# A change to a kernel

A Trainium2 kernel in raw Bass. Each change is traced through the code before it is run; then its result is given, and at the end why.

## The inputs

The reference program's inputs, by name, type and shape:

~~~text
x: float32 [2, 1024, 256]
cond_1024: float32 [2, 256]
L0_cond_weight: float32 [1, 256, 256, 1]
L0_ffn_weight: float32 [256, 256]
L0_ffn_aux_weight1: float32 [256, 256]
L0_ffn_aux_weight2: float32 [256, 256]
L0_ffn_bias: float32 [256]
L1_cond_Wq1: float32 [256, 256]
L1_cond_bq1: float32 [256]
L1_cond_Wq2: float32 [256, 256]
L1_cond_bq2: float32 [256]
L1_cond_Wk1: float32 [256, 256]
L1_cond_bk1: float32 [256]
L1_cond_Wk2: float32 [256, 256]
L1_cond_bk2: float32 [256]
L1_cond_Wv: float32 [512, 256]
L1_cond_bv: float32 [256]
L1_cond_alpha: float32 []
L1_ffn_clip_x: float32 [1]
L1_ffn_clip_down: float32 [1]
L1_ffn_w_gate: float32 [704, 256]
L1_ffn_w_up: float32 [704, 256]
L1_ffn_w_down: float32 [256, 704]
~~~

## The kernel

This version passes the check below. Parts that the changes do not touch are left out, as marked.

~~~python
import math
import struct
from contextlib import ExitStack
import concourse.bass as bass
from concourse import mybir
P = 128
B, L, D, I = 2, 1024, 256, 704
DC = D // P
NQ = L // D
TOK = B * L
NT = TOK // P
TPB = L // P
HALF = 512
NH = TOK // HALF
NG = NH
QP = 256
NP = TOK // QP
PPB = L // QP
IF = I // P
IREST = I - IF * P
IC = IF + 1
QMAX = 127.0
MAGIC = 1.5 * 2.0 ** 23
MIX_SCALE = 1.0 / math.sqrt(D)
ATT_SCALE = 1.0 / math.sqrt(D)
F32 = mybir.dt.float32
F32R = mybir.dt.float32r
BF16 = mybir.dt.bfloat16
I8 = mybir.dt.int8
ALU = mybir.AluOpType
ACT = mybir.ActivationFunctionType
X_AXIS = mybir.AxisListType.X
TWO_BF16_ONES = struct.unpack("<f", struct.pack("<I", 0x3F803F80))[0]
assert 2 * IREST == P and DC == 2 and B == 2
def misc_schedule():
    after_scores = {}
    for g in range(1, NG):
        for c in range(DC):
            after_scores[2 * (g - 1) + c] = ("query", g, c)
    after_attend = {4: ("gate", 0), 5: ("gate", 1), 6: ("up", 0)}
    order = [after_scores[0], after_scores[1]]
    for g in range(2, NP):
        order.append(("out", g - 2))
        order += [t[g] for t in (after_scores, after_attend) if g in t]
    at_end = [("out", NP - 2), ("tile", 0), ("up", 1), ("tile", 1)]
    return after_scores, after_attend, at_end, order + at_end
def build_block(nc, x, xT, columns, mix_w, mix_wT, l0_wT, l0_a1, l0_a2, wq1, wq2, wq2T, bq2, wk1, wk2, wk2T, bk2,
                wv, w_gate, w_up, w_down, out):
    after_scores, after_attend, at_end, misc_order = misc_schedule()
    misc_at = {item: n for n, item in enumerate(misc_order)}
    def misc_reads(item):
        return sum(i[0] not in ("query",) for i in misc_order[:misc_at[item] + 1])
    units = [(i, tp * L) for tp in range(B) for i in range(IF)] + [(IF, 0)]
    NU = len(units)
    POOL_UNITS = [2, 4, 6, 8, 9]
    WARM0, WARM1 = 6, 5
    AHEAD = 1
    NMAX = NU - 2
    def units_upto(u, on_pool):
        return sum((v in POOL_UNITS) == on_pool for v in range(u + 1))
    def sums(u):
        return 2 * (u + 1)
    pieces = [(0, 0, "dve", "dve"), (0, 1, "act", "act"), (0, 2, "dve", "pool"), (0, 3, "dve", "pool"),
              (0, 4, "act", "act"), (0, IF, "dve", "dve"),
              (1, 0, "dve", "pool"), (1, 1, "act", "act"), (1, 2, "dve", "pool"), (1, 3, "dve", "pool"),
              (1, 4, "act", "act"), (1, IF, "dve", "pool"),
              (2, 0, "dve", "pool"), (2, 1, "act", "act"), (2, 2, "dve", "pool"), (2, 3, "dve", "pool"),
              (2, 4, "act", "act"),
              (3, 0, "dve", "pool"), (3, 1, "act", "act"), (3, 2, "dve", "pool"), (3, 3, "dve", "pool"),
              (3, 4, "act", "act")]
    def low_half_on(g, k):
        return "dve" if g == NP - 1 and k > 0 else "pool"
    def low_halves(g, k, engine):
        return sum(low_half_on(i, j) == engine for i in range(g + 1) for j in range(4) if (i, j) <= (g, k))
    def rounded_upto(piece, engine):
        return sum(q[2] == engine for q in pieces[:pieces.index(piece) + 1])
    def widened_upto(piece, engine):
        return sum(q[3] == engine for q in pieces[:pieces.index(piece) + 1])
    with ExitStack() as ctx:
        def sb(name, shape, dt, scope=ctx):
            return scope.enter_context(nc.sbuf_tensor(name, shape, dt))
        def sem(name):
            return ctx.enter_context(nc.semaphore(name))
        ident = sb("ident", [P, P], F32)
        identb = sb("identb", [P, P], BF16)
        ones = sb("ones", [P, P], F32)
        cols = sb("cols", [P, 19], F32)
# ... lines 88 to 91 left out
        VW = D + 2
# ... lines 93 to 96 left out
        gateT = sb("gateT", [P, DC, I], BF16)
        upT = sb("upT", [P, DC, I], BF16)
# ... lines 99 to 132 left out
        with ExitStack() as scope:
            wgn = sb("wgn", [P, IC, D], F32, scope)
            wun = sb("wun", [P, IC, D], F32, scope)
            wdn = sb("wdn", [P, DC, I], F32, scope)
            w8g = sb("w8g", [P, IC * D], BF16, scope)
        w8 = [w8g] + [wgn[:, k * IC // 2:(k + 1) * IC // 2, :].bitcast(BF16).rearrange("p a b -> p (a b)")
                      for k in range(2)]
        sb("hold_weights", [P, 2 * IC * D + DC * I + IC * D // 2], F32)
        with ExitStack() as scope:
            xh = sb("xh", [P, B, DC, NQ * D], F32R, scope)
# ... lines 143 to 160 left out
        with ExitStack() as scope:
            hid = sb("hid", [P, IF, TOK], F32, scope)
            hidr = sb("hidr", [P, L], F32, scope)
            hq = sb("hq", [P, IF, TOK], BF16, scope)
            hqr = sb("hqr", [P, L], BF16, scope)
            xq = sb("xq", [P, DC, TOK], BF16, scope)
            xi = sb("xi", [P, DC, TOK], I8, scope)
            hi8 = sb("hi8", [P, IF, TOK], I8, scope)
            hir = sb("hir", [P, L], I8, scope)
            sil = sb("sil", [P, 4, L], F32, scope)
            upc = sb("upc", [P, 2, L], F32, scope)
        ps = ctx.enter_context(nc.psum_tensor("ps", [P, 8, HALF], F32))
        MISC, MAXB = 7, 6
        own_bank = {("out", NP - 2): 2, ("tile", 0): 3, ("tile", 1): MAXB, ("up", 1): 4}
        down_bank = (5, 4)
        def o_bank(g, t):
            return t if g == NP - 1 else 4 + t
        def value_bank(v):
            return (6, 7, 4, 5)[v] if v < 4 else (5, 7, 4)[v % 3]
        def out_bank(n, c, s):
            return 0 if (n, c, s.start) == (NH - 1, DC - 1, D) else DC * n + c
        MIX_BANK = (6, 4)
        AMAX_BANK, HMAX_BANK, WARM_BANK = 1, 5, 7
        rrow = wvf[:, 0:B, :]
        bq2_row, bk2_row = on_s[:, 0, :], on_s[:, 1, :]
        junk_row = spread[:].bitcast(BF16)
# ... lines 187 to 197 left out
        def col(name, i=0, n=1):
            a = cs[name][0] + i
            return small[:, a:a + n]
        def flat(t):
            return t.rearrange("p a b -> p (a b)")
# ... lines 203 to 225 left out
        x1T_ready, x1h_ready, x1l_ready = sem("x1T_ready"), sem("x1h_ready"), sem("x1l_ready")
        q0_ps = sem("q0_ps")
        qh_ready, ql_ready = sem("qh_ready"), sem("ql_ready")
        v_ps, vh_ready, vl_ready = sem("v_ps"), sem("vh_ready"), sem("vl_ready")
        vxc_ready, rcol_ready = sem("vxc_ready"), sem("rcol_ready")
        rrow_ps, rrow_ready = sem("rrow_ps"), sem("rrow_ready")
        misc_ps, misc_used = sem("misc_ps"), sem("misc_used")
        s_ps, kmax_ready, kmaxT_ps = sem("s_ps"), sem("kmax_ready"), sem("kmaxT_ps")
        top_ready, top_ps, d_ready, p_ready = sem("top_ready"), sem("top_ps"), sem("d_ready"), sem("p_ready")
        pth_ready, ptl_ready = sem("pth_ready"), {e: sem(f"ptl_ready_{e}") for e in ("dve", "pool")}
        o_ps, o_ready, rank_ps = sem("o_ps"), sem("o_ready"), sem("rank_ps")
        sige_ready = sem("sige_ready")
        winv_ready, w8_ready = sem("winv_ready"), sem("w8_ready")
        pool_step, dve_step = sem("pool_step"), sem("dve_step")
        am_ready, amT_ps = sem("am_ready"), sem("amT_ps")
        scales_ready = sem("scales_ready")
        ix_ready, xi_dve, xi_act = sem("ix_ready"), sem("xi_dve"), sem("xi_act")
        xq_dve, xq_act, xq_pool = sem("xq_dve"), sem("xq_act"), sem("xq_pool")
        gate_ps, up_ps, sil_ready, upc_ready = sem("gate_ps"), sem("up_ps"), sem("sil_ready"), sem("upc_ready")
        hid_dve, hid_pool = sem("hid_dve"), sem("hid_pool")
        hm_ready, hmT_ps, ih_ready = sem("hm_ready"), sem("hmT_ps"), sem("ih_ready")
        downT_ps, downT_ready = sem("downT_ps"), sem("downT_ready")
        rounded = {e: sem(f"rounded_{e}") for e in ("dve", "act")}
        hq_ready = {e: sem(f"hq_ready_{e}") for e in ("dve", "act", "pool")}
        yT_ps, yT_ready, stored = sem("yT_ps"), sem("yT_ready"), sem("stored")
        def blocks(bank):
            return ps[:, bank, :].rearrange("p (c n) -> p c n", c=DC)
        def x_rows(b, c):
            return x[b].rearrange("(c p q) f -> c p (q f)", p=P, q=NQ)[c]
        def half(n):
            return slice((n % 2) * HALF, (n % 2 + 1) * HALF)
        def hidden(u):
            i, t = units[u]
            return hid[:, i, t:t + L] if i < IF else hidr[:]
        def queries(t, g, k):
            return t[:, 0, k, (g // 2) % 2 * HALF + g % 2 * QP:(g // 2) % 2 * HALF + (g % 2 + 1) * QP]
        def query_group(t, g, c):
            return t[:, 0, c, half(g)]
        def piece_of(full, short, piece):
            n, i = piece[:2]
            s = slice(n * HALF, (n + 1) * HALF)
            return full[:, i, s] if i < IF else short[:, s]
        def x_piece(t, n, c):
            return t[:, c, n * HALF:(n + 1) * HALF]
        def multiplied(u):
            pool_has_it = u in POOL_UNITS
            return hid_pool if pool_has_it else hid_dve, units_upto(u, pool_has_it) + (not pool_has_it)
        block = ctx.enter_context(nc.Block())
        @block.sync
        def _(sp):
            def two_tiles(w):
                return w.rearrange("(c p) n -> p c n", p=P)
# ... lines 278 to 288 left out
            def x_turned(n):
                sp.dma_start(xTs[:, n], xT[n].rearrange("c p t -> p c t")).then_inc(ld_xT[n], 16)
# ... lines 291 to 299 left out
            sp.dma_start(wk1s[:], two_tiles(wk1)).then_inc(ld_k1, 16)
            x_turned(2)
            sp.dma_start(wvf[:], wv.rearrange("(c p) n -> p c n", p=P)).then_inc(ld_v, 16)
            x_turned(3)
            sp.wait_ge(g_ps, 1)
            sp.wait_ge(vec_ps, 1)
            sp.wait_ge(uw_ready, 2 * DC)
            for w, wn in ((w_gate, wgn), (w_up, wun)):
                sp.dma_start(wn[:, 0:IF, :], w[0:IF * P, :].rearrange("(c p) n -> p c n", p=P)).then_inc(ld_ffn, 16)
                for side in range(2):
                    sp.dma_start(wn[side * IREST:(side + 1) * IREST, IF, :], w[IF * P:I, :]).then_inc(ld_ffn, 16)
            sp.dma_start(wdn[:], w_down.rearrange("(c p) n -> p c n", p=P)).then_inc(ld_ffn, 16)
            for n in range(NH - 1):
                for c in range(DC):
                    sp.wait_ge(yT_ready, n * DC + c + 1)
                    sp.dma_start(out[n, c], x1T[:, n, c, :]).then_inc(stored, 16)
            n = NH - 1
            sp.wait_ge(yT_ready, n * DC + 1)
            sp.dma_start(out[n, 0], x1T[:, n, 0, :]).then_inc(stored, 16)
            for k in range(2):
                s = slice(k * D, (k + 1) * D)
                sp.wait_ge(yT_ready, n * DC + 2 + k)
                sp.dma_start(out[n, 1, :, s], x1T[:, n, 1, s]).then_inc(stored, 16)
            sp.wait_ge(stored, 16 * (NH * DC + 1))
        @block.scalar
        def _(act):
            act.dma_start(cols[:], columns).then_inc(ld_cols, 16)
            act.wait_ge(ones_ready, 1)
            act.activation(col("junk"), ones[:, 0:1], ACT.Sqrt)
            def copy(dst, src, ready):
                act.activation(dst, src, ACT.Copy).then_inc(ready, 1)
            def row_norms():
                act.wait_ge(ld_mixT, 16)
                act.activation(flat(wsq), flat(wlT), ACT.Square).then_inc(wsq_ready, 1)
                act.wait_ge(s2_ready, 1)
                act.activation(col("rt", 0, 4), col("s2", 0, 4), ACT.Sqrt).then_inc(rt_ready, 1)
            def x0_hi(h, cs=range(DC)):
                for c in cs:
                    act.wait_ge(ld_x0[h][c], 16)
                    copy(xh[:, 0, c, half(h)], xn[:, 0, c, half(h)], xh_ready)
            def x1_hi(c):
                act.wait_ge(ld_x1[c], 16)
                copy(xh[:, 1, c, :], xn[:, 1, c, :], xh_ready)
            def mixT_hi(b):
                act.wait_ge(ld_cols, 16)
                for i in range(DC):
                    act.wait_ge(wT_ps, b * DC + i + 1)
                    act.activation(wTh[:, b, i, :], ps[:, MIX_BANK[b] + i, 0:D], ACT.Copy,
                                   scale=ycol[:, b * DC + i:b * DC + i + 1]).then_inc(wTh_ready, 1)
            def mixed_hi(n, cs=range(DC)):
                for c in cs:
                    act.wait_ge(ct_ps, n * DC + c + 1)
                    copy(cth[:, n % 2, c, :], ps[:, c, :], cth_ready)
            def layer0_out(n):
                for c in range(DC):
                    act.wait_ge(h_ps, n * DC + c + 1)
                    act.activation(x1T[:, n, c, :], ps[:, 2 + c, :], ACT.Tanh,
                                   bias=cols[:, C_BIAS + c:C_BIAS + c + 1]).then_inc(tanh_ready, 1)
                for c in range(DC):
                    act.wait_ge(x1T_ready, n * DC + c + 1)
                    copy(x1h[:, n // 2, c, half(n)], x1T[:, n, c, :], x1h_ready)
# ... lines 361 to 384 left out
            mixed_hi(3)
            def query_hi(g, c, src):
                act.activation(query_group(xh, g, c), src, ACT.Identity, bias=col("ucol", c)).then_inc(qh_ready, 1)
            layer0_out(2)
            act.wait_ge(za_ready, 3)
# ... lines 390 to 396 left out
            def value_hi(v, bank):
                copy(vh[:, v, 0:D], ps[:, bank, 0:D], vh_ready)
            def softmax(g, between={}):
                for k in range(4):
                    act.wait_ge(d_ready, 4 * g + k + 1)
                    act.activation(prob[:, 2 * k:2 * k + 2, :], prob[:, 2 * k:2 * k + 2, :], ACT.Exp,
                                   scale=ATT_SCALE).then_inc(p_ready, 1)
                    if k == 0 and g >= 2:
                        act.wait_ge(o_ps, 2 * (g - 1))
                    act.wait_ge(p_ready, 4 * g + k + 1)
                    copy(pth[g % 2][:, 2 * k:2 * k + 2, :], prob[:, 2 * k:2 * k + 2, :], pth_ready)
                    if k in between:
                        between[k]()
            def out_hi(item):
                act.wait_ge(misc_ps, misc_at[item] + 1)
                kind, n = item
                g, tiles = (n, 2) if kind == "out" else (NP - 1, 1)
                at_token = g * QP + (0 if kind == "out" else n * P)
                src = ps[:, own_bank.get(item, MISC), 0:tiles * D].rearrange("p (t c q) -> p t c q", t=tiles, c=DC)
                dst = outT[:, :, at_token:at_token + tiles * P].rearrange("p c (t q) -> p c t q", t=tiles)
                copy(dst, src.rearrange("p t c q -> p c t q"), misc_used)
            def extra_read(item):
                act.wait_ge(misc_ps, misc_at[item] + 1)
                if item[0] == "query":
                    query_hi(item[1], item[2], ps[:, MISC, :])
                elif item[0] in ("out", "tile"):
                    out_hi(item)
                else:
                    src = ps[:, own_bank.get(item, MISC), :].bitcast(BF16)
                    kind, c = item
                    act.activation((gateT if kind == "gate" else upT)[:, c, :], src[:, 0:I],
                                   ACT.Copy).then_inc(misc_used, 1)
            for v in range(NT):
                act.wait_ge(v_ps, v + 1)
                value_hi(v, value_bank(v))
            extra_read(after_scores[0])
            def rank_rows():
                act.wait_ge(rrow_ps, 1)
                copy(flat(rrow), ps[:, MISC, :], rrow_ready)
            softmax(0, {1: rank_rows})
            extra_read(after_scores[1])
            softmax(1)
            for g in range(2, NP):
                extra_read(("out", g - 2))
                if g in after_scores:
                    extra_read(after_scores[g])
                softmax(g, {2: lambda: extra_read(after_attend[g])} if g in after_attend else {})
            extra_read(at_end[0])
            act.activation(col("junk"), ones[:, 0:1], ACT.Silu)
            for item in at_end[1:]:
                extra_read(item)
            act.wait_ge(ix_ready, 1)
            act.wait_ge(misc_used, misc_reads(("tile", 1)))
            act.activation(x_piece(xi, 0, 1), x_piece(outT, 0, 1), ACT.Copy, scale=col("ix")).then_inc(xi_act, 1)
            act.wait_ge(xi_act, 1)
            copy(x_piece(xq, 0, 1), x_piece(xi, 0, 1), xq_act)
            act.wait_ge(xi_dve, 2)
            copy(x_piece(xq, 1, 0), x_piece(xi, 1, 0), xq_act)
            act.activation(x_piece(xi, 2, 0), x_piece(outT, 2, 0), ACT.Copy, scale=col("ix")).then_inc(xi_act, 1)
            act.wait_ge(scales_ready, 1)
            def silu(u, s=slice(0, L)):
                act.activation(sil[:, u % 4, s], flat(ps[:, 4 * (u % 2):4 * (u % 2) + 2, :])[:, s], ACT.Silu,
                               scale=gus[:, units[u][0]:units[u][0] + 1]).then_inc(sil_ready, 1)
            def up_copy(u):
                m, up_row = units_upto(u, True) - 1, IC + units[u][0]
                act.wait_ge(up_ps, sums(u))
                if m >= 2:
                    act.wait_ge(hid_pool, m - 1)
                act.activation(upc[:, m % 2, :], flat(ps[:, 4 * (u % 2) + 2:4 * (u % 2) + 4, :]), ACT.Copy,
                               scale=gus[:, up_row:up_row + 1]).then_inc(upc_ready, 1)
            for u in range(NU):
# ... lines 468 to 478 left out
            for c in range(DC):
                act.wait_ge(downT_ps, c + 1)
                copy(downT[:, :, c * P:(c + 1) * P],
                     ps[:, down_bank[c], :].bitcast(BF16)[:, 0:IC * P].rearrange("p (i n) -> p i n", i=IC), downT_ready)
            act.wait_ge(ih_ready, 1)
            for q in pieces:
                if q[2] == "act":
                    act.activation(piece_of(hi8, hir, q), piece_of(hid, hidr, q), ACT.Copy,
                                   scale=col("ih")).then_inc(rounded["act"], 1)
                if q[3] == "act":
# ... lines 489 to 491 left out
        def _(dve):
            steps = [0]
            def link(ins):
                steps[0] += 1
                ins.then_inc(dve_step, 1)
                dve.wait_ge(dve_step, steps[0])
            def low(dst, src, hi, ready):
                dve.tensor_tensor(dst, src, hi.bitcast(F32), ALU.subtract).then_inc(ready, 1)
            dve.memset(gateT[:, 0, 0:HALF].bitcast(F32), TWO_BF16_ONES).then_inc(warm_ready, 1)
            dve.memset(ones[:], 1.0).then_inc(ones_ready, 1)
            dve.wait_ge(ones_ready, 1)
# ... lines 503 to 517 left out
            def row_scales(b):
                for o in range(DC):
                    dve.tensor_scalar(diag[:, b, o, :], ident[:], col("dn", o * B + b), None,
                                      ALU.mult).then_inc(diag_ready, 1)
# ... lines 522 to 526 left out
            def mixT_lo(b):
                for i in range(DC):
                    dve.wait_ge(wTh_ready, b * DC + i + 1)
                    dve.scalar_tensor_tensor(out=wTl[:, b, i, :], in0=ps[:, MIX_BANK[b] + i, 0:D],
                                             scalar=ycol[:, b * DC + i:b * DC + i + 1], in1=wTh[:, b, i, :].bitcast(F32),
                                             op0=ALU.mult, op1=ALU.subtract).then_inc(wTl_ready, 1)
            mixT_lo(0)
            row_scales(1)
            def mixed_lo(n, cs=range(DC)):
                for c in cs:
                    dve.wait_ge(cth_ready, n * DC + c + 1)
                    low(ctl[:, n % 2, c, :], ps[:, c, :], cth[:, n % 2, c, :], ctl_ready)
            def layer0_add(n):
                dve.wait_ge(ld_xT[n], 16)
                for c in range(DC):
                    dve.wait_ge(tanh_ready, n * DC + c + 1)
                    t = x1T[:, n, c, :]
                    dve.scalar_tensor_tensor(out=t, in0=xTs[:, n, c, :], scalar=1.0, in1=t, op0=ALU.mult,
                                             op1=ALU.add, accum_out=col("xs", n * DC + c)).then_inc(x1T_ready, 1)
# ... lines 546 to 592 left out
            def broadcast_softmax():
                dve.wait_ge(ea_ready, B)
                link(dve.tensor_scalar(col("se", 0, 2), col("ea", 0, 2), float(L), None, ALU.mult))
                link(dve.reciprocal(col("re", 0, 2), col("se", 0, 2)))
                link(dve.tensor_tensor(col("re", 0, 2), col("re", 0, 2), col("ea", 0, 2), ALU.mult))
                link(dve.tensor_scalar(col("nap", 0, 2), col("re", 0, 2), scal[:, 0:1], -1.0, ALU.mult, ALU.mult))
                link(dve.tensor_scalar(col("coef", 0, 2), col("nap", 0, 2), float(L), 1.0, ALU.mult, ALU.add))
                dve.wait_ge(sige_ready, 1)
                link(dve.tensor_scalar(col("sg", 0, 2), col("ew", 0, 2), 1.0, None, ALU.add))
                link(dve.reciprocal(col("sg", 0, 2), col("sg", 0, 2)))
                link(dve.tensor_scalar(col("sg127", 0, 2), col("sg", 0, 2), 1.0 / QMAX, None, ALU.mult))
            def rank_one_vectors():
                xs = col("xs", 0, 8).rearrange("p (b h c) -> p b h c", b=B, h=2)
                link(dve.tensor_tensor(col("xsum", 0, 4).rearrange("p (b c) -> p b c", b=B), xs[:, :, 0, :],
                                       xs[:, :, 1, :], ALU.add))
                for b in range(B):
                    into = [col(v, 0, 4).rearrange("p (c b) -> p c b", b=B)[:, :, b] for v in ("vx", "vc")]
                    dve.tensor_scalar(into[0], col("xsum", b * DC, DC), col("nap", b), None,
                                      ALU.mult).then_inc(vxc_ready, 1)
                    dve.tensor_scalar(into[1], cols[:, C_COND + b * DC:C_COND + (b + 1) * DC], col("coef", b), None,
                                      ALU.mult).then_inc(vxc_ready, 1)
            def query_lo(g, c, src):
                dve.wait_ge(qh_ready, g * DC + c + 1)
                dve.scalar_tensor_tensor(out=query_group(xl, g, c), in0=src, scalar=col("ucol", c),
                                         in1=query_group(xh, g, c).bitcast(F32), op0=ALU.add,
                                         op1=ALU.subtract).then_inc(ql_ready, 1)
# ... lines 619 to 624 left out
            def value_lo(v, bank):
                dve.wait_ge(vh_ready, v + 1)
                dve.tensor_scalar(tcol[:, v:v + 1], ps[:, bank, D:D + 1], col("bb0"), None, ALU.add)
                low(vl[:, v, 0:D], ps[:, bank, 0:D], vh[:, v, 0:D], vl_ready)
            def key_max(g, h):
                dve.wait_ge(s_ps, 2 * g + h + 1)
                ins = dve.tensor_reduce(kmax[:, h, :], flat(ps[:, 2 * h:2 * h + 2, :]).rearrange("p (k q) -> p q k", k=4),
                                        X_AXIS, ALU.max)
                if h:
                    link(ins)
                    dve.tensor_tensor(kmax[:, 0, :], kmax[:, 0, :], kmax[:, 1, :], ALU.max).then_inc(kmax_ready, 1)
            def query_max(g):
                t = tcol[:, 2 * g:2 * g + 2]
                dve.wait_ge(kmaxT_ps, g + 1)
                link(dve.tensor_reduce(col("mx", 0, 2), ps[:, MAXB, 0:QP].rearrange("p (t k) -> p t k", t=2), X_AXIS,
                                       ALU.max))
                link(dve.tensor_tensor(col("m2", 0, 2), col("mx", 0, 2), t, ALU.add))
                dve.tensor_tensor(col("nb", 0, 2), col("m2", 0, 2), t, ALU.subtract).then_inc(top_ready, 1)
            def distances(g, between={}):
                dve.wait_ge(top_ps, g + 1)
                link(dve.tensor_copy(qmax, ps[:, MAXB, QP:2 * QP]))
                for k in range(4):
                    if g >= 1:
                        e = low_half_on(g - 1, k)
                        dve.wait_ge(ptl_ready[e], low_halves(g - 1, k, e))
                    dve.tensor_tensor(prob[:, 2 * k:2 * k + 2, :], ps[:, k, :].rearrange("p (k q) -> p k q", k=2),
                                      qmax.unsqueeze(1).broadcast_to([P, 2, QP]), ALU.subtract).then_inc(d_ready, 1)
                    if k in between:
                        between[k]()
            def prob_lo(g):
                for k in range(4):
                    if low_half_on(g, k) == "dve":
                        dve.wait_ge(pth_ready, 4 * g + k + 1)
                        low(ptl[:, g % 2, 2 * k:2 * k + 2, :], prob[:, 2 * k:2 * k + 2, :],
                            pth[g % 2][:, 2 * k:2 * k + 2, :], ptl_ready["dve"])
            def attention_out(g, tiles=(0, 1)):
# ... lines 661 to 667 left out
                for t in tiles:
                    dve.scalar_tensor_tensor(out=on_s[:, t, :], in0=ps[:, o_bank(g, t), 0:D], scalar=col("rl", t),
                                             in1=rrow[:, g // PPB, :], op0=ALU.mult,
                                             op1=ALU.add).then_inc(o_ready, 1)
                dve.wait_ge(o_ready, 2 * g + tiles[-1] + 1)
            def absolute_max(dst, src, axes):
                dve.tensor_reduce(dst, src, axes, ALU.max, apply_absolute_value=True).then_inc(am_ready, 1)
            def out_max(g):
                absolute_max(amax[:, g:g + 1], on_s, mybir.AxisListType.XY)
            def ffn_weight_scales(k, part):
                dve.wait_ge(ld_ffn, 16 * 7)
                wn, at_col, n = ((wgn, 0, IC // 2), (wun, IC, IC // 2), (wdn, 2 * IC, DC // 2))[k]
                s = slice(at_col + part * n, at_col + (part + 1) * n)
                link(dve.tensor_reduce(wmax[:, s], wn[:, part * n:(part + 1) * n, :], X_AXIS, ALU.max,
                                       apply_absolute_value=True))
                link(dve.tensor_scalar(wsc[:, s], wmax[:, s], 1.0 / QMAX, None, ALU.mult))
                dve.reciprocal(winv[:, s], wsc[:, s]).then_inc(winv_ready, 1)
            def extra_lo(item):
                dve.wait_ge(misc_ps, misc_at[item] + 1)
                query_lo(item[1], item[2], ps[:, MISC, :])
            def rank_one_columns():
                dve.wait_ge(rank_ps, 1)
                for c in range(DC):
                    dve.scalar_tensor_tensor(out=col("rcol", c * B, B), in0=col("coef", 0, 2),
                                             scalar=cols[:, C_BV + c:C_BV + c + 1],
                                             in1=ps[:, MISC, 2 * c:2 * c + 2],
                                             op0=ALU.mult, op1=ALU.add).then_inc(rcol_ready, 1)
# ... lines 695 to 722 left out
            prob_lo(NP - 1)
            dve.wait_ge(am_ready, NP - 1)
            dve.wait_ge(misc_ps, misc_at[("out", NP - 2)] + 1)
            absolute_max(on_x[:, 2 * D:2 * D + 1], amax[:, 0:NP - 1], X_AXIS)
            attention_out(NP - 1, (0,))
            absolute_max(on_x[:, 2 * D + 1:], on_s[:, 0, :], X_AXIS)
            attention_out(NP - 1, (1,))
            dve.wait_ge(am_ready, NP + 1)
            absolute_max(col("am"), on_x[:, D:], X_AXIS)
            dve.wait_ge(amT_ps, 1)
# ... lines 733 to 736 left out
            def x_round(n, c):
                dve.tensor_scalar(x_piece(xi, n, c), x_piece(outT, n, c), col("ix"), None,
                                  ALU.mult).then_inc(xi_dve, 1)
            dve.wait_ge(misc_used, misc_reads(("tile", 1)))
            def x_widen(n, c, count):
                dve.wait_ge(xi_dve, count)
                dve.tensor_copy(x_piece(xq, n, c), x_piece(xi, n, c)).then_inc(xq_dve, 1)
# ... lines 744 to 752 left out
            def multiply(u, s=slice(0, L)):
                i, k = units[u][0], u % 2
                dve.scalar_tensor_tensor(out=hidden(u)[:, s], in0=flat(ps[:, 4 * k + 2:4 * k + 4, :])[:, s],
                                         scalar=gus[:, IC + i:IC + i + 1], in1=sil[:, u % 4, s], op0=ALU.mult,
                                         op1=ALU.mult).then_inc(hid_dve, 1)
            maxima_taken = [0]
            def hidden_max(u, n=1):
                i, t = units[u]
                for v in range(u, u + n):
                    dve.wait_ge(*multiplied(v))
                m = maxima_taken[0]
                maxima_taken[0] += 1
                dve.tensor_reduce(hmax[:, m:m + 1], hidden(u) if n == 1 else hid[:, i:i + n, t:t + L],
                                  X_AXIS if n == 1 else mybir.AxisListType.XY, ALU.max,
                                  apply_absolute_value=True).then_inc(hm_ready, 1)
            def unit(u):
                dve.wait_ge(sil_ready, u + 2)
                dve.wait_ge(up_ps, sums(u))
                multiply(u)
# ... lines 772 to 797 left out
            def down_out(n, c, s=slice(0, HALF)):
                t = x1T[:, n, c, s]
                dve.scalar_tensor_tensor(out=t, in0=ps[:, out_bank(n, c, s), s], scalar=col("dsc", c), in1=t,
                                         op0=ALU.mult, op1=ALU.add).then_inc(yT_ready, 1)
            def widen(q):
                dve.wait_ge(rounded[q[2]], rounded_upto(q, q[2]))
                dve.tensor_copy(piece_of(hq, hqr, q), piece_of(hi8, hir, q)).then_inc(hq_ready["dve"], 1)
# ... lines 805 to 829 left out
        def _(pool):
# ... lines 831 to 834 left out
            pool.wait_ge(ident_ready, 1)
            pool.tensor_copy(identb[:], ident[:]).then_inc(ident_ready, 1)
            def x_lo(b, c, s, part):
                pool.wait_ge(xh_ready, part)
                pool.tensor_tensor(xl[:, b, c, s], xn[:, b, c, s], xh[:, b, c, s].bitcast(F32),
                                   ALU.subtract).then_inc(xl_pool, 1)
            steps = [0]
            def link(ins):
                steps[0] += 1
                ins.then_inc(pool_step, 1)
                pool.wait_ge(pool_step, steps[0])
            def x1_lo(n):
                for c in range(DC):
                    pool.wait_ge(x1h_ready, n * DC + c + 1)
                    pool.tensor_tensor(x1l[:, n // 2, c, half(n)], x1T[:, n, c, :],
                                       x1h[:, n // 2, c, half(n)].bitcast(F32), ALU.subtract).then_inc(x1l_ready, 1)
# ... lines 851 to 856 left out
            def ffn_weight(k, rows, n):
                wn = (wgn, wun, wdn)[k]
                pool.wait_ge(winv_ready, 2 * k + rows[0] // n + 1)
                if k == 1:
                    pool.wait_ge(w8_ready, IC)
                for i in rows:
                    j = k * IC + i
# ... lines 864 to 867 left out
                    pool.tensor_scalar(w8[k][:, i * width:(i + 1) * width], w, -MAGIC, 1.0, ALU.add,
                                       ALU.mult).then_inc(w8_ready, 1)
            def prob_lo(g):
                for k in range(4):
                    if low_half_on(g, k) == "pool":
                        pool.wait_ge(pth_ready, 4 * g + k + 1)
                        pool.tensor_tensor(ptl[:, g % 2, 2 * k:2 * k + 2, :], prob[:, 2 * k:2 * k + 2, :],
                                           pth[g % 2][:, 2 * k:2 * k + 2, :].bitcast(F32),
                                           ALU.subtract).then_inc(ptl_ready["pool"], 1)
# ... lines 877 to 883 left out
            def x_widen(n, c, rounded_by, count):
                pool.wait_ge(rounded_by, count)
                pool.tensor_copy(x_piece(xq, n, c), x_piece(xi, n, c)).then_inc(xq_pool, 1)
# ... lines 887 to 901 left out
        def _(pe):
            def square_mm(bank, aT, b):
                for m in range(DC):
                    for k in range(DC):
                        last = pe.matmul(ps[:, bank, m * D:(m + 1) * D], aT[:, k, m * P:(m + 1) * P], b[:, k, :],
                                         start=(k == 0), stop=(k == DC - 1))
                return last
            def keep_warm(bank, n):
                for _ in range(n):
                    pe.matmul(ps[:, bank, :], identb[:], gateT[:, 0, 0:HALF], start=True, stop=True)
            def three_passes(dst, operands, before=None):
                passes = [p for ah, al, bh, bl in operands for p in ((ah, bh), (ah, bl), (al, bh))]
                for n, (a, b) in enumerate(passes):
                    if before:
                        before(n)
                    last = pe.matmul(dst, a, b, start=(n == 0), stop=(n == len(passes) - 1))
                return last
# ... lines 919 to 936 left out
            def project(n):
                pe.wait_ge(ctl_ready, DC * (n + 1))
                if n == 0:
                    pe.wait_ge(ml_ready, 1)
                for c in range(DC):
                    if n >= 1:
                        pe.wait_ge(tanh_ready, (n - 1) * DC + c + 1)
                    three_passes(ps[:, 2 + c, :], [(mh[:, k, c * P:(c + 1) * P], ml[:, k, c * P:(c + 1) * P],
                                                    cth[:, n % 2, k, :], ctl[:, n % 2, k, :])
                                                   for k in range(DC)]).then_inc(h_ps, 1)
            def warm(n):
                for _ in range(n):
                    pe.matmul(ps[:, 0, :], gateT[:, 0, 0:P], gateT[:, 0, 0:HALF], start=True, stop=True)
            def scaled_T(b):
                pe.wait_ge(diag_ready, DC * (b + 1))
                for i in range(DC):
                    for o in range(DC):
                        last = pe.matmul(ps[:, MIX_BANK[b] + i, o * P:(o + 1) * P], wl[:, o, i * P:(i + 1) * P],
                                         diag[:, b, o, :], start=True, stop=True)
                    last.then_inc(wT_ps, 1)
            def cond_vectors(at_col, w):
                for m in range(DC):
                    for k in range(DC):
                        last = pe.matmul(ps[:, 7, at_col + 2 * m:at_col + 2 * m + 2], w[:, k, m * P:(m + 1) * P],
                                         ycol[:, k:k + DC + 1:DC], start=(k == 0), stop=(k == DC - 1))
                return last
            def query(g, c, bank):
                b = g // 2
                pe.wait_ge(x1l_ready, DC * (g + 1))
                return three_passes(ps[:, bank, :], [(gh[:, k, c * P:(c + 1) * P], gl[:, k, c * P:(c + 1) * P],
                                                      x1h[:, b, k, half(g)], x1l[:, b, k, half(g)])
                                                     for k in range(DC)])
# ... lines 969 to 1006 left out
            def value(v, bank):
                b, t = v // TPB, slice((v % TPB) * P, (v % TPB + 1) * P)
                if v % 4 == 0:
                    pe.wait_ge(x1l_ready, DC * (v // 4 + 1))
                return three_passes(ps[:, bank, 0:VW], [(x1h[:, b, k, t], x1l[:, b, k, t], wvh[:, k, :], wvl[:, k, :])
                                                        for k in range(DC)])
# ... lines 1013 to 1029 left out
            def key_max_T(g):
                pe.wait_ge(kmax_ready, g + 1)
                for t in range(2):
                    last = pe.transpose(ps[:, MAXB, t * P:(t + 1) * P], kmax[:, 0, t * P:(t + 1) * P], ident[:])
                last.then_inc(kmaxT_ps, 1)
            def spread_top(g):
                pe.wait_ge(top_ready, g + 1)
                for t in range(2):
                    last = pe.transpose(ps[:, MAXB, QP + t * P:QP + (t + 1) * P], col("nb", t).broadcast_to([P, P]),
                                        ident[:])
                last.then_inc(top_ps, 1)
            def attend(g, also=None):
                b = g // PPB
                if g == 0:
                    pe.wait_ge(vl_ready, NT)
                    pe.wait_ge(ones_ready, 3)
                for t in range(2):
                    if g >= 1:
                        pe.wait_ge(o_ready, 2 * (g - 1) + t + 1)
                    def before(n):
                        if t == 0 and n % 6 == 0:
                            e = low_half_on(g, n // 6)
                            pe.wait_ge(ptl_ready[e], low_halves(g, n // 6, e))
                        if also and (t, n) in also:
                            also[(t, n)]()
                    q = slice(t * P, (t + 1) * P)
                    three_passes(ps[:, 4 + t, 0:VW],
                                 [(pth[g % 2][:, k, q], ptl[:, g % 2, k, q], vh[:, b * TPB + k, :], vl[:, b * TPB + k, :])
                                  for k in range(TPB)], before).then_inc(o_ps, 1)
            def attend_last():
                g, b = NP - 1, B - 1
                def product(t, k, w, v, **ends):
                    return pe.matmul(ps[:, o_bank(g, t), 0:VW], w[:, k, t * P:(t + 1) * P], v[:, b * TPB + k, :],
                                     start=ends.get("start", False), stop=ends.get("stop", False))
                def high_halves(m, t):
                    for k in (2 * m, 2 * m + 1):
                        product(t, k, pth[g % 2], vh, start=(k == 0))
                        product(t, k, pth[g % 2], vl)
                def low_halves_of(m, t):
                    e = low_half_on(g, m)
                    pe.wait_ge(ptl_ready[e], low_halves(g, m, e))
                    for k in (2 * m, 2 * m + 1):
                        last = product(t, k, ptl[:, g % 2], vh, stop=(k == TPB - 1))
                    return last
                for m in range(3):
                    pe.wait_ge(pth_ready, 4 * g + m + 1)
                    if m == 0:
                        pe.wait_ge(d_ready, 4 * g + 2)
                    for t in range(2):
                        high_halves(m, t)
                    if m == 2:
                        do_extra(at_end[0])
                    if m >= 1:
                        for t in range(2):
                            low_halves_of(m - 1, t)
                pe.wait_ge(pth_ready, 4 * g + 4)
                for t in range(2):
                    high_halves(3, t)
                    low_halves_of(2, t)
                    low_halves_of(3, t).then_inc(o_ps, 1)
            def misc_turn(item):
                if misc_at[item] == 0:
                    pe.wait_ge(vl_ready, NT - 2)
                    return
                if misc_at[item] == 1:
                    pe.wait_ge(rrow_ready, 1)
                kind, *at_ = [i for i in misc_order[:misc_at[item]] if i not in own_bank][-1]
                if kind == "query":
                    pe.wait_ge(ql_ready, DC * at_[0] + at_[1] + 1)
                else:
                    pe.wait_ge(misc_used, misc_reads((kind, *at_)))
            def out_T(item):
                kind, n = item
                g, tiles = (n, (0, 1)) if kind == "out" else (NP - 1, (n,))
                pe.wait_ge(o_ready, 2 * g + tiles[-1] + 1)
                for m, t in enumerate(tiles):
                    for c in range(DC):
                        at_col = m * D + c * P
                        last = pe.transpose(ps[:, own_bank.get(item, MISC), at_col:at_col + P],
                                            on_s[:, t, c * P:(c + 1) * P], ident[:])
                return last
            def ffn_weight_T(kind, c):
                k = {"gate": 0, "up": 1}[kind]
                pe.wait_ge(w8_ready, (k + 1) * IC)
                dst = ps[:, own_bank.get((kind, c), MISC), :].bitcast(BF16)
                for i in range(IC):
                    m = P if i < IF else IREST
                    last = pe.transpose(dst[:, i * P:i * P + m], w8[k][0:m, i * D + c * P:i * D + (c + 1) * P],
                                        identb[0:m, 0:m])
                return last
            def down_weight_T(c):
                pe.wait_ge(w8_ready, 2 * IC + DC)
                dst = ps[:, down_bank[c], :].bitcast(BF16)
                for i in range(IF):
                    pe.transpose(dst[:, i * P:(i + 1) * P], w8[2][:, c * I + i * P:c * I + (i + 1) * P], identb[:])
                pe.transpose(dst[:, IF * P:IC * P], w8[2][:, (c + 1) * I - P:(c + 1) * I], identb[:])
                pe.transpose(dst[0:IREST, IF * P:IC * P], w8[2][:, (c + 1) * I - IREST:(c + 1) * I],
                             identb[:]).then_inc(downT_ps, 1)
            def do_extra(item):
                if item not in own_bank:
                    misc_turn(item)
                elif item[0] == "up":
                    pe.wait_ge(o_ready, 2 * (NP - 2) + 2)
                else:
                    pe.wait_ge(d_ready, 4 * NP)
                if item[0] == "query":
                    last = query(item[1], item[2], MISC)
                elif item[0] in ("out", "tile"):
                    last = out_T(item)
                else:
                    last = ffn_weight_T(*item)
                last.then_inc(misc_ps, 1)
            def rank_rows():
                pe.wait_ge(ql_ready, DC + 1)
                pe.wait_ge(rcol_ready, DC)
                for b in range(B):
                    for c in range(DC):
                        last = pe.transpose(ps[:, MISC, b * D + c * P:b * D + (c + 1) * P],
                                            col("rcol", c * B + b).broadcast_to([P, P]), ident[:])
                last.then_inc(rrow_ps, 1)
            def values(vs):
                for v in vs:
                    if v == 0:
                        pe.wait_ge(wv_ready, 8)
                        pe.wait_ge(za_ready, 3)
                    if v == 2:
                        pe.wait_ge(x1T_ready, DC * NH)
                    if v >= 4:
                        pe.wait_ge(vl_ready, v - 2)
                    if v == 4:
                        pe.wait_ge(rcol_ready, DC)
                    value(v, value_bank(v)).then_inc(v_ps, 1)
            def rank_column(m):
                if m == 0:
                    pe.wait_ge(vxc_ready, 2 * B)
                    pe.wait_ge(vl_ready, 2)
                for k in range(DC):
                    for n, (w, v) in enumerate(((wvf[:, DC + k, :], "vx"), (wvf[:, k, :], "vc"))):
                        last = pe.matmul(ps[:, MISC, 2 * m:2 * m + 2], w[:, m * P:(m + 1) * P], col(v, k * B, B),
                                         start=(k == 0 and n == 0), stop=(k == DC - 1 and n == 1))
                return last
            def values_before_rank():
                values((2, 3))
                rank_column(0)
            values((0, 1))
            project(3)
            scores(0, {4: values_before_rank, 6: lambda: rank_column(1).then_inc(rank_ps, 1)})
            values(range(4, 9))
            key_max_T(0)
            values(range(9, 13))
            spread_top(0)
            values(range(13, NT))
            do_extra(after_scores[0])
            for g in range(1, NP):
                scores(g, {4: lambda: do_extra(("out", g - 2))} if g >= 2 else {4: rank_rows})
                if g in after_scores:
                    do_extra(after_scores[g])
                attend(g - 1, {(0, 15): lambda: key_max_T(g), (1, 3): lambda: spread_top(g)})
                if g in after_attend:
                    do_extra(after_attend[g])
            attend_last()
            for item in at_end[1:]:
                do_extra(item)
            def ffn_half(u, g, a):
                i, t0 = units[u]
                k = u % 2
                for side in range(1 if i < IF else 2):
                    lo, m = (0, P) if i < IF else (side * IREST, IREST)
                    t = t0 + side * L + a * HALF
                    h = t // HALF
                    if h < 2:
                        pe.wait_ge(xq_dve, h + 1)
                        pe.wait_ge(xq_act, h + 1)
                    else:
                        pe.wait_ge(xq_pool, 2 * (h - 1))
                    for c in range(DC):
                        last = pe.matmul(ps[lo:lo + m, 4 * k + 2 * g + a, :], (gateT, upT)[g][:, c, i * P:i * P + m],
                                         xq[:, c, t:t + HALF], start=(c == 0), stop=(c == DC - 1))
                return last.then_inc(up_ps if g else gate_ps, 1)
            def up_read(u):
                return (upc_ready, units_upto(u, True)) if u in POOL_UNITS else multiplied(u)
            def spread_max(column, bank):
                return pe.transpose(ps[:, bank, 0:P], column.broadcast_to([P, P]), ident[:])
            pe.wait_ge(am_ready, NP + 2)
            spread_max(col("am"), AMAX_BANK).then_inc(amT_ps, 1)
            keep_warm(0, 7)
            pe.wait_ge(misc_used, misc_reads(misc_order[-1]))
            for a in range(2):
                for g in range(2):
                    ffn_half(0, g, a)
            for g in range(2):
                for a in range(2):
                    ffn_half(1, g, a)
            def gate(u):
                pe.wait_ge(sil_ready, u)
                for a in range(2):
                    ffn_half(u, 0, a)
            gate(2)
            for u in range(2, NU):
                if u + 1 < NU:
                    gate(u + 1)
                pe.wait_ge(*up_read(u - 2))
                for a in range(2):
# ... lines 1233 to 1243 left out
            def down(n):
                b = n // 2
                side = slice(b * IREST, (b + 1) * IREST)
                def product(i, c, start, stop, s=slice(0, HALF)):
                    dst, w = ps[:, out_bank(n, c, s), s], slice(c * P, (c + 1) * P)
                    if i < IF:
                        t = n * HALF
                        return pe.matmul(dst, downT[:, i, w], hq[:, i, t + s.start:t + s.stop], start=start, stop=stop)
                    t = n % 2 * HALF
                    return pe.matmul(dst, downT[side, IF, w], hqr[side, t + s.start:t + s.stop], start=start,
                                     stop=stop)
                def piece_ready(i):
                    q = [q for q in pieces if q[:2] == (n, i)]
                    if q:
                        pe.wait_ge(hq_ready[q[0][3]], widened_upto(q[0], q[0][3]))
                order = list(range(IC)) if n < 2 else [IF] + list(range(IF))
                last_block = n == NH - 1
                for i in order:
# ... lines 1262 to 1276 left out
INPUTS = ["x", "x_turned", "columns", "L0_cond_weight", "mix_turned", "L0_ffn_turned", "L0_ffn_aux_weight1",
# ... lines 1278 to 1292 left out
def kernel(**inputs):
# ... lines 1294 to 1298 left out
    for name, a in laid_out(np, {name: np.asarray(a) for name, a in inputs.items()}).items():
        arrays[f"in_{name}"] = a
        args.append(nc.dram_tensor(f"in_{name}", a.shape, mybir.dt.from_np(a.dtype), kind="ExternalInput").ap())
    args.append(nc.dram_tensor("result", (NH, DC, P, HALF), F32, kind="ExternalOutput").ap())
# ... lines 1303 to 1307 left out
~~~

## The check

Each version is built for the chip and then run in the instruction-level simulator with its race detector on. The run must end, and the outputs must be finite and agree with the reference within bounds. A version can fail by a data race, a semaphore race, a deadlock, NaN or inf, wrong values, a read of memory that it has not written, or a refusal by the build. The simulator fills memory that was never written with NaN and refuses most reads of bytes that still belong to an earlier tile.

## Change 1, to the kernel above

~~~diff
--- before.py
+++ after.py
@@ -37,16 +37,15 @@
     for g in range(1, NG):
         for c in range(DC):
             after_scores[2 * (g - 1) + c] = ("query", g, c)
-    after_attend = {4: ("gate", 0), 5: ("gate", 1), 6: ("up", 0)}
     order = [after_scores[0], after_scores[1]]
     for g in range(2, NP):
         order.append(("out", g - 2))
-        order += [t[g] for t in (after_scores, after_attend) if g in t]
-    at_end = [("out", NP - 2), ("tile", 0), ("up", 1), ("tile", 1)]
-    return after_scores, after_attend, at_end, order + at_end
+        order += [after_scores[g]] if g in after_scores else []
+    at_end = [("out", NP - 2), ("tile", 0), ("tile", 1)]
+    return after_scores, at_end, order + at_end
 def build_block(nc, x, xT, columns, mix_w, mix_wT, l0_wT, l0_a1, l0_a2, wq1, wq2, wq2T, bq2, wk1, wk2, wk2T, bk2,
                 wv, w_gate, w_up, w_down, out):
-    after_scores, after_attend, at_end, misc_order = misc_schedule()
+    after_scores, at_end, misc_order = misc_schedule()
     misc_at = {item: n for n, item in enumerate(misc_order)}
     def misc_reads(item):
         return sum(i[0] not in ("query",) for i in misc_order[:misc_at[item] + 1])
@@ -171,7 +170,7 @@
             upc = sb("upc", [P, 2, L], F32, scope)
         ps = ctx.enter_context(nc.psum_tensor("ps", [P, 8, HALF], F32))
         MISC, MAXB = 7, 6
-        own_bank = {("out", NP - 2): 2, ("tile", 0): 3, ("tile", 1): MAXB, ("up", 1): 4}
+        own_bank = {("out", NP - 2): 2, ("tile", 0): 3, ("tile", 1): MAXB}
         down_bank = (5, 4)
         def o_bank(g, t):
             return t if g == NP - 1 else 4 + t
@@ -235,7 +234,7 @@
         pth_ready, ptl_ready = sem("pth_ready"), {e: sem(f"ptl_ready_{e}") for e in ("dve", "pool")}
         o_ps, o_ready, rank_ps = sem("o_ps"), sem("o_ready"), sem("rank_ps")
         sige_ready = sem("sige_ready")
-        winv_ready, w8_ready = sem("winv_ready"), sem("w8_ready")
+        winv_ready, w8_ready, w8_turned = sem("winv_ready"), sem("w8_ready"), sem("w8_turned")
         pool_step, dve_step = sem("pool_step"), sem("dve_step")
         am_ready, amT_ps = sem("am_ready"), sem("amT_ps")
         scales_ready = sem("scales_ready")
@@ -309,6 +308,12 @@
                 for side in range(2):
                     sp.dma_start(wn[side * IREST:(side + 1) * IREST, IF, :], w[IF * P:I, :]).then_inc(ld_ffn, 16)
             sp.dma_start(wdn[:], w_down.rearrange("(c p) n -> p c n", p=P)).then_inc(ld_ffn, 16)
+            for k, wT in enumerate((gateT, upT)):
+                for i in range(IC):
+                    m = P if i < IF else IREST
+                    sp.wait_ge(w8_ready, k * IC + i + 1)
+                    sp.dma_start_transpose(wT[:, :, i * P:i * P + m],
+                                           w8[k][0:m, i * D:(i + 1) * D]).then_inc(w8_turned, 16)
             for n in range(NH - 1):
                 for c in range(DC):
                     sp.wait_ge(yT_ready, n * DC + c + 1)
@@ -419,13 +424,8 @@
                 act.wait_ge(misc_ps, misc_at[item] + 1)
                 if item[0] == "query":
                     query_hi(item[1], item[2], ps[:, MISC, :])
-                elif item[0] in ("out", "tile"):
+                else:
                     out_hi(item)
-                else:
-                    src = ps[:, own_bank.get(item, MISC), :].bitcast(BF16)
-                    kind, c = item
-                    act.activation((gateT if kind == "gate" else upT)[:, c, :], src[:, 0:I],
-                                   ACT.Copy).then_inc(misc_used, 1)
             for v in range(NT):
                 act.wait_ge(v_ps, v + 1)
                 value_hi(v, value_bank(v))
@@ -440,7 +440,7 @@
                 extra_read(("out", g - 2))
                 if g in after_scores:
                     extra_read(after_scores[g])
-                softmax(g, {2: lambda: extra_read(after_attend[g])} if g in after_attend else {})
+                softmax(g)
             extra_read(at_end[0])
             act.activation(col("junk"), ones[:, 0:1], ACT.Silu)
             for item in at_end[1:]:
@@ -1108,15 +1108,6 @@
                         last = pe.transpose(ps[:, own_bank.get(item, MISC), at_col:at_col + P],
                                             on_s[:, t, c * P:(c + 1) * P], ident[:])
                 return last
-            def ffn_weight_T(kind, c):
-                k = {"gate": 0, "up": 1}[kind]
-                pe.wait_ge(w8_ready, (k + 1) * IC)
-                dst = ps[:, own_bank.get((kind, c), MISC), :].bitcast(BF16)
-                for i in range(IC):
-                    m = P if i < IF else IREST
-                    last = pe.transpose(dst[:, i * P:i * P + m], w8[k][0:m, i * D + c * P:i * D + (c + 1) * P],
-                                        identb[0:m, 0:m])
-                return last
             def down_weight_T(c):
                 pe.wait_ge(w8_ready, 2 * IC + DC)
                 dst = ps[:, down_bank[c], :].bitcast(BF16)
@@ -1128,16 +1119,12 @@
             def do_extra(item):
                 if item not in own_bank:
                     misc_turn(item)
-                elif item[0] == "up":
-                    pe.wait_ge(o_ready, 2 * (NP - 2) + 2)
                 else:
                     pe.wait_ge(d_ready, 4 * NP)
                 if item[0] == "query":
                     last = query(item[1], item[2], MISC)
-                elif item[0] in ("out", "tile"):
+                else:
                     last = out_T(item)
-                else:
-                    last = ffn_weight_T(*item)
                 last.then_inc(misc_ps, 1)
             def rank_rows():
                 pe.wait_ge(ql_ready, DC + 1)
@@ -1185,8 +1172,6 @@
                 if g in after_scores:
                     do_extra(after_scores[g])
                 attend(g - 1, {(0, 15): lambda: key_max_T(g), (1, 3): lambda: spread_top(g)})
-                if g in after_attend:
-                    do_extra(after_attend[g])
             attend_last()
             for item in at_end[1:]:
                 do_extra(item)
@@ -1214,6 +1199,7 @@
             spread_max(col("am"), AMAX_BANK).then_inc(amT_ps, 1)
             keep_warm(0, 7)
             pe.wait_ge(misc_used, misc_reads(misc_order[-1]))
+            pe.wait_ge(w8_turned, 16 * 2 * IC)
             for a in range(2):
                 for g in range(2):
                     ffn_half(0, g, a)
~~~

### Trace

1. Hunks in order.
- `misc_schedule`: drops `after_attend` and `("up", 1)`; `misc_order` holds only query, out and tile items, and `misc_at` renumbers.
- `own_bank`: loses `("up", 1): 4`.
- Semaphores: adds `w8_turned`.
- sync queue: adds 12 `sp.dma_start_transpose` from `w8[0]`, `w8[1]` into `gateT`, `upT`, each after a `w8_ready` wait, each adding 16 to `w8_turned`.
- scalar: removes the PSUM-to-SBUF copies into `gateT`/`upT` and their `misc_used` increments; `softmax(g)` has no `between` for g >= 2.
- tensor: removes `ffn_weight_T`, its `w8_ready` waits, the "up" branch with its `o_ready` wait, and the calls after `attend`.
- tensor: adds `pe.wait_ge(w8_turned, 16 * 2 * IC)` after `keep_warm(0, 7)`.

2. Schedule counts. NG = 4, NP = 8. `after_scores` has keys 0 to 5. `misc_order` is query(1,0), query(1,1), out 0, query(2,0), out 1, query(2,1), out 2, query(3,0), out 3, query(3,1), out 4, out 5, then out 6, tile 0, tile 1: 15 items. The tensor queue issues query(1,0) before the loop, query(1,1) at g = 1, then `("out", g - 2)` inside `scores(g)` and the query after it, out 6 inside `attend_last`, and both tiles. Each adds one to `misc_ps`, in list order. The scalar queue reads query 0, query 1, then out and query per g, then `at_end`. Orders agree. `misc_reads(("tile", 1))` is 7 outs + 2 tiles = 9, and `out_hi` raises `misc_used` exactly 9 times. No hang over these counts.

3. Could bank MISC be overwritten early with fewer items? For out 4, misc_turn finds the previous non-own item query(3,1) and waits `ql_ready` 3*2+1+1 = 8; for out 5 the previous is out 4 and the wait is `misc_used` at `misc_reads`. Every predecessor in bank 7 still has a wait naming it. Closed by `misc_turn`.

4. The removed "up" branch waited `o_ready` 14 before writing bank 4. Bank 4 is next written by `ffn_half(1, ...)`. Before it, `pe.wait_ge(am_ready, NP + 2)` stands, raised only after the vector engine's `attention_out` of group 7, which follows its reads of group 6 in bank 4. Bank 6 (tile 1) and bank 7 (out 5) are covered by `pe.wait_ge(misc_used, misc_reads(misc_order[-1]))`. No uncovered bank.

5. Source of the transposes: are the bytes written? `ffn_weight` raises `w8_ready` at its last operation per piece (two printed lines; part is left out). The sync queue waits `k * IC + i + 1`: 1 for the first trip, 6 for gate's last, 7 for up's first, 12 for the last. Pool starts k = 1 only after `w8_ready` is IC, so values follow that order. `w8[0]` is `w8g`; `w8[1]` is the first half of `wgn`, `w8[2]` the second half, so the later k = 2 pieces do not overwrite `w8[1]`. `hold_weights` keeps the region: 2*IC*D + DC*I + IC*D/2 floats is the sum of the four buffers. The source holds.

6. Is the operand legal? The Trainium skill, on DMA bandwidth and descriptors, allows a plain transpose from SP with 2-byte data, into SBUF, with partitions a multiple of 16 and 32-byte alignment. Source is bf16 [128, 256] or [64, 256]; destination is [128, 2, 128] or [128, 2, 64]. Column starts are i*256 bytes, row pitch between the two c planes is 704*2 = 1408 = 44*32 bytes. Counts match: 256 = 2*128 columns. The layout wanted by `ffn_half` is gateT[p, c, n] = weight[n, c*128 + p], the natural reading of this three-dimensional output. The skill does not say how that output is split, so this point stays slightly open. All transposes ride SP, so no second transposing stream is added in the printed lines.

7. `w8_turned` count: 12 DMAs of 16 give 192; the tensor wait is 16*2*6 = 192, the full total, so partial increments cannot satisfy it. After it `ffn_half` may read `gateT` and `upT`. The last trip's write is included. No semaphore race here.

8. Could the sync queue hang the stores? The `w8_ready` waits need Pool and the vector engine's `winv_ready`, which need `ld_ffn`, issued earlier on this same queue. Stores come after `yT_ready`, much later. No cycle among printed waits.

9. Who else touches `gateT`? The vector engine first fills it: `dve.memset(gateT[:, 0, 0:HALF].bitcast(F32), TWO_BF16_ONES)`. The tensor engine reads that region as dummy data: `warm(n)` reads `gateT[:, 0, 0:P]` and `gateT[:, 0, 0:HALF]`, and `keep_warm` does `pe.matmul(ps[:, bank, :], identb[:], gateT[:, 0, 0:HALF], ...)`. The early `warm` calls are in left-out lines; the sync queue's `g_ps` and `vec_ps` waits precede the FFN loads, so reads before those increments are ordered ahead of the transposes.

10. Is the late `keep_warm(0, 7)` ordered against the transposes? Its position is after `spread_max(col("am"), AMAX_BANK).then_inc(amT_ps, 1)` and before both `misc_used` and the new `w8_turned` wait. It reads `gateT[:, 0, 0:512]`. Gate transposes i = 0 to 3 write `gateT[:, :, i*128:i*128+128]`, exactly these 512 columns in plane c = 0. Before the change, the gate copies were scalar writes counted in `misc_used`, and later `misc_turn` waits (for out 5, on up 0 or a preceding read) put them ahead of `keep_warm`. That chain was removed with the hunks.

11. Is there a substitute chain? A DMA's landing is known from the full count of its completion semaphore, as the DMA page of the Trainium skill states. `w8_turned` is waited on in one place only, the tensor queue line below `keep_warm`. No other engine waits on it, so neither `am_ready`, `d_ready`, `o_ready` nor `misc_used` can carry it to the tensor engine. `w8_ready`, which Pool raises, precedes the transposes rather than following them. In the other direction, the sync queue waits on nothing the tensor engine raises after `keep_warm` before issuing them. So write and read are unordered both ways. The product in bank 0 is dead, since `ffn_half(0, 0, 0)` starts it anew; values are not harmed, but the access pair remains.

12. `identb`, also read by `keep_warm`: the lost tensor `w8_ready` waits used to follow Pool's copy. `ptl_ready["pool"]` in `attend` is raised later on the same Pool queue. That is a weaker matter than step 11 and needs no verdict.

13. Weighing: counts, banks, sources and the final consumer wait close. The transposing operand carries a small refusal risk. The unordered pair is gate transposes writing `gateT[:, 0, 0:512]` against seven `keep_warm` matmuls reading it, on every schedule without a semaphore path. The forecast is that the race detector reports this as a data race in SBUF.

Verdict before the run: it fails with a data race (chance of passing: 13 in 100).

### Result

The version failed with a data race.

~~~text
RaceCondition: Single-core race (core 0)
READ(gateT) without proper synchronization with prior op WRITE(gateT) that updates w8_turned to 16, but this READ only waited on w8_turned >= 0. The prior op is SDMA packets on HWDGE queue of SP (qSPDynamicHW) engines 0,1,2,3,4,5,6,7,8,9,10,11,12,13,14,15 (#31 on engine 0).
Prior Instruction I-87 :  SP DmaTransposeAnt wait:S[w8_ready]>=1 out=[dt.bfloat16@gateT_set:[[1408, 128], [704, 2], [1, 128]]] in=[dt.bfloat16@w8g_set:[[1536, 128], [1, 256]]] tile_src_rows=16 tile_src_cols=128  update:S[w8_turned]+=16
Current Instruction I-2759 :  PE Matmult out=[dt.float32@ps_set:[[4096, 128], [1, 512]]] in=[dt.bfloat16@gateT_set:[[1408, 128], [1, 512]], dt.bfloat16@identb_set:[[128, 128], [1, 128]]] start_tensor_calc=True stop_tensor_calc=True tile_size=(128, 128) tile_position=(0, 0) 
~~~

## Trying a fix

Steps 10 and 11 found it. I-2759 matches a `keep_warm(0, 7)` matmul; it reads `gateT[:, 0, 0:512]`, waited on `w8_turned` >= 0. I-87 is the first gate transpose, raising `w8_turned` to 16. The existing wait for 192 must stand above those reads.

~~~diff
--- before.py
+++ after.py
@@ -1198,7 +1198,7 @@
             pe.wait_ge(am_ready, NP + 2)
             spread_max(col("am"), AMAX_BANK).then_inc(amT_ps, 1)
+            pe.wait_ge(w8_turned, 16 * 2 * IC)
             keep_warm(0, 7)
             pe.wait_ge(misc_used, misc_reads(misc_order[-1]))
-            pe.wait_ge(w8_turned, 16 * 2 * IC)
             for a in range(2):
                 for g in range(2):
~~~

All 12 transposes land before the first late dummy read, and `ffn_half` stays behind the same wait. `spread_max` still raises `amT_ps` first, and the transposes need nothing the tensor queue raises after it, so no cycle arises. The early `warm` reads are likely ordered by `g_ps` and `vec_ps`. The main risk is the transposes' output layout, whose values the race may have hidden, or another dummy read in left-out lines. Chance of passing: 77 in 100.

The patched version passed the check.

The run confirms that with the full wait ahead of the seven dummy matmuls no race is reported and the values agree; the patched version was not run on a chip. It cures the fault and keeps the whole change. It gives up the overlap of those matmuls with transposes still in flight. That the early `warm` reads are ordered by `g_ps` and `vec_ps` rests on left-out lines, as the forecast's "likely" admits.

## Why change 1 failed

The deciding rule, from the DMA page of the Trainium skill, is that a DMA's data counts as landed only at its full semaphore count. In the first kernel the scalar engine filled `gateT` and raised `misc_used`; for `("out", 5)`, `misc_turn` made the tensor queue wait for the read of `("up", 0)`, hence for both gate copies, before `keep_warm`.

On a chip the results would not suffer, by the code: the warming product goes to bank 0, which `ffn_half(0, 0, 0)` overwrites with `start=(c == 0)` over all 128 partitions and 512 columns, after the full wait. The checker objects to a read whose value is discarded (not run on a chip).

The trace in hindsight. Steps 10 and 11 decided it, and both hold. The recounts of steps 2, 3 and 7 hold too: 15 items, 9 `misc_used` reads, `ql_ready` 8, 12 transposes, 192. Step 9 rests on left-out lines for where `warm` is called, and step 5 partly on those of `ffn_weight`. The doubt in step 6 about the three-dimensional output is settled for the build and the simulator: the patched version gives right values with the same transposes. Step 12's doubt about `identb` drew no report in the patched version. Neither result settles the chip. No second fault was reported.

To carry over. When the writer of a buffer moves from a compute engine to a DMA with a new semaphore, find every reader of that buffer, including warming matmuls whose result is thrown away, and check that a wait for the full count is ordered before each of them that is not already ordered ahead of the DMA.
